# A change to a kernel

A Trainium2 kernel in raw Bass. Each change is traced through the code before it is run; then its result is given, and at the end why.

## The inputs

From the reference program:

~~~python
kernel_name = 'mk_seq_preln_d1_jaxref_r8_46ca5b'
_drawn_inputs = setup_inputs
def setup_inputs(seed: int=0):
    np.random.seed(seed)
    _w = jnp.asarray
    def _L0_attn_setup():
        import jax, jax.numpy as jnp
        import numpy as np
        D_MODEL = 128
        N_HEADS = 16
        D_HIDDEN = 512
        BATCH = 2
        N_CTX = 256
        def _split_heads(t, n_heads):
            B, S, D = t.shape
            return t.reshape(B, S, n_heads, D // n_heads).transpose(0, 2, 1, 3)
        key = jax.random.key(seed)
        ks = jax.random.split(key, 4)
        scale = 0.02
        x = jax.random.normal(ks[0], (BATCH, N_CTX, D_MODEL), dtype=jnp.float32)
        Wk = jax.random.normal(ks[1], (D_MODEL, D_MODEL), dtype=jnp.float32) * scale
        bk = jnp.zeros((D_MODEL,), dtype=jnp.float32)
        Wv = jax.random.normal(ks[2], (D_MODEL, D_HIDDEN), dtype=jnp.float32) * scale
        bv = jnp.zeros((D_HIDDEN,), dtype=jnp.float32)
        Wf = jax.random.normal(ks[3], (D_HIDDEN, D_MODEL), dtype=jnp.float32) * scale
        bf = jnp.zeros((D_MODEL,), dtype=jnp.float32)
        return {'x': x, 'Wk': Wk, 'bk': bk, 'Wv': Wv, 'bv': bv, 'Wf': Wf, 'bf': bf}
    _L0_attn_in = _L0_attn_setup()
    def _L0_ffn_setup():
        import jax, jax.numpy as jnp
        import numpy as np
        B, N, DIM = (2, 256, 128)
        HEADS, DIM_HEAD, EXPERTS = (8, 64, 8)
        SCALE = DIM_HEAD ** (-0.5)
        key = jax.random.key(seed)
        ks = jax.random.split(key, 6)
        dim_inner = HEADS * DIM_HEAD
        return {'x': jax.random.normal(ks[0], (B, N, DIM), jnp.float32), 'w_q': jax.random.normal(ks[1], (DIM, dim_inner), jnp.float32) * 0.02, 'w_k': jax.random.normal(ks[2], (DIM, dim_inner), jnp.float32) * 0.02, 'w_gate': jax.random.normal(ks[3], (DIM, HEADS * EXPERTS), jnp.float32) * 0.02, 'value_experts': jax.random.normal(ks[4], (EXPERTS, HEADS, DIM, DIM_HEAD), jnp.float32) * 0.02, 'output_experts': jax.random.normal(ks[5], (EXPERTS, HEADS, DIM_HEAD, DIM), jnp.float32) * 0.02}
    _L0_ffn_in = _L0_ffn_setup()
    _d = {'L0_attn_x': _L0_attn_in['x'], 'L0_attn_Wk': _L0_attn_in['Wk'], 'L0_attn_bk': _L0_attn_in['bk'], 'L0_attn_Wv': _L0_attn_in['Wv'], 'L0_attn_bv': _L0_attn_in['bv'], 'L0_attn_Wf': _L0_attn_in['Wf'], 'L0_attn_bf': _L0_attn_in['bf'], 'L0_ffn_w_q': _L0_ffn_in['w_q'], 'L0_ffn_w_k': _L0_ffn_in['w_k'], 'L0_ffn_w_gate': _L0_ffn_in['w_gate'], 'L0_ffn_value_experts': _L0_ffn_in['value_experts'], 'L0_ffn_output_experts': _L0_ffn_in['output_experts']}
    _x0 = _d['L0_attn_x']
    _d['L0_attn_x'] = jax.random.normal(jax.random.fold_in(jax.random.key(seed), 1), (8, 512, 128), dtype=_x0.dtype)
    del _x0
    return _d
def setup_inputs(seed=0):
    import zlib
    import numpy as np
    out = dict(_drawn_inputs(seed))
    spreads = {'L0_attn_bk': (0.0, 0.8), 'L0_attn_bv': (0.0, 0.738), 'L0_attn_bf': (0.0, 0.1)}
    factors = {'L0_attn_Wk': 8.0,
     'L0_attn_Wv': 8.0,
     'L0_attn_Wf': 5.086,
     'L0_ffn_w_q': 8.0,
     'L0_ffn_w_k': 8.0,
     'L0_ffn_w_gate': 8.0,
     'L0_ffn_value_experts': 8.0,
     'L0_ffn_output_experts': 8.0}
    for name, (base, spread) in spreads.items():
        noise = np.random.default_rng([zlib.crc32(name.encode()), seed]).standard_normal(out[name].shape)
        drawn = base * np.exp(spread * noise) if base else spread * noise
        out[name] = jnp.asarray(drawn.astype(out[name].dtype))
    for name, factor in factors.items():
        out[name] = (out[name] * factor).astype(out[name].dtype)
    return out
~~~

## The kernel

This version passes the check below. Parts that the changes do not touch are left out, as marked.

~~~python
import concourse.bass as bass
from concourse import mybir
from contextlib import ExitStack
from dataclasses import dataclass
F32 = mybir.dt.float32
F32R = mybir.dt.float32r
BF16 = mybir.dt.bfloat16
U32 = mybir.dt.uint32
ALU = mybir.AluOpType
ACT = mybir.ActivationFunctionType
AX = mybir.AxisListType
B, S, D = 8, 512, 128
P = 128
T = S // P
E = 8
HEADS = {"A": 16, "F": 8}
DV = {"A": 32, "F": 64}
GROUPS = 4
HG = {k: HEADS[k] // GROUPS for k in "AF"}
SPLIT_AT = 2
STAGES = 3
TILES = (((3, 0),), ((1, 0), (0, 256)), ((2, 0),))
EXP_LN = "natural_log_exp_and_others"
UNITS = {k: GROUPS * STAGES * HG[k] for k in "AF"}
NST = GROUPS * STAGES
DH = D // HEADS["A"]
SLICES = T
PARTS = 3
STACK = PARTS * PARTS * DH
KROWS = 96
NEG, POS = -3.0e38, 3.0e38
JUNK = 3
GS = 7
STEPS = {"A": 4, "F": 3}
EPS = 1e-5
SCALE = 0.125
RESTACK = {"A": 2 * PARTS + 1, "F": 2}
SENDS = 12
WRITES = 2 * PARTS
MROWS = {"A": PARTS, "F": 2}
BANK = {("F", "xT", 0): 0, ("F", "gate", 0): 4, ("F", "gmT", 0): 4, ("A", "xT", 0): 0, ("A", "K", 0): 0,
# ... lines 42 to 46 left out
VALUES = [(2 * p + t, e) for p in range(T // 2) for e in range(E) for t in range(2)]
VALUES_AT = {p: range(*r) for p, r in enumerate(((0, 0), (0, 12), (12, 22), (22, T * E)))}
MAX_FROM, NEGATE_AT, TRANSPOSE_AT = 20, 27, 30
N_MAX = 2 * STAGES * HG["F"]
MAX_AT = {MAX_FROM + n: range(N_MAX * n // (T * E - MAX_FROM), N_MAX * (n + 1) // (T * E - MAX_FROM))
          for n in range(T * E - MAX_FROM)}
def choices(n):
    return sum(e > 0 for t, e in VALUES[:n])
TURN = E
def place(phases):
    at, u = {}, 0
    for phase, steps, first, units in phases:
        at.update({(phase, n): [] for n in range(steps)})
        for m in range(units):
            at[phase, first + m * (steps - first) // units].append(u)
            u += 1
    assert u == T * E - TURN
    return at
FIRST_AT = 12
FIRST = {FIRST_AT + n: (n,) for n in range(STAGES * HG["A"])}
OUTPUTS = place([("F", UNITS["F"], 14, 8), ("pre", STAGES * HG["A"], 0, 6), ("A", 3 * STAGES * HG["A"], 0, 10)])
PREP = {"stats": 24, "norm": 26, "xT": 28, "q0": 29, "q_rest": 30, "q1": 31, "q2": 32, "K": 32, "k0": 34, "k_rest": 35,
        "k1": 36, "k2": 37}
HOTS_AT = {("F", 1): 0, ("F", 4): 1, ("A", 0): 2, ("A", 4): 3}
# ... lines 71 to 74 left out
    def count(self, batch, n):
        return max(self.per * batch + n, 0)
def build(nc, x, wk, bk, wv, bv, wf, bf, wq, wkf, wg, ve, oe, ident, consts, out):
    ctx = ExitStack()
    with ctx:
        def sb(name, shape, dt=F32):
            return ctx.enter_context(nc.sbuf_tensor(name, shape, dt))
        def sem(name, per=1):
            return Tally(ctx.enter_context(nc.semaphore(name)), per)
# ... lines 84 to 90 left out
        wf_sb = sb("wf_sb", [P, GROUPS, D])
        hots = sb("hots", [P, 2, E, S], BF16)
        ident_sb = sb("ident_sb", [P, P])
        ident_b = sb("ident_b", [P, P], BF16)
# ... lines 95 to 108 left out
        val = sb("val", [P, T, S])
        osb = sb("osb", [P, GROUPS, S])
        pt = sb("pt", [P, 8, S])
        at = sb("at", [P, 2, S])
        y_sb = at[:, 1]
        gmt = sb("gmt", [64, S], BF16)
        masked = sb("masked", [P, JUNK, S])
# ... lines 116 to 126 left out
        zmax, zlow, zabs, lng = sb("zmax", [P, T * 8]), sb("zlow", [P, T * 8]), sb("zabs", [P, T * 8]), sb("lng", [P, T * 8])
        gflat = osb[:].rearrange("p a b -> p (a b)")
        g_s, g_w = gflat[:, 0:256], gflat[:, 256:512]
        hot = gflat[:, 768:1024].bitcast(U32)
        hot_b = gflat[:, 1024:1152].bitcast(BF16).rearrange("p (t c) -> p t c", c=64)
        ve_raw = oe_sb[:].rearrange("p (e c) d -> p e (c d)", e=E)
        hots_raw = hots[:].rearrange("p a e n -> p (a e n)").bitcast(F32)
        raw = {"wq": hots_raw[:, 0:512], "wkf": hots_raw[:, 512:1024], "wg": hots_raw[:, 1024:1088]}
        rest = xn["F"][:].rearrange("p t d -> p (t d)")
        osb3 = masked[:, 0]
        def part(n):
            return masked[:, n // 2, :].bitcast(BF16)[:, (n % 2) * S:(n % 2) * S + S]
        def by_head(ap):
            return ap.rearrange("p (a e) -> p a e", e=E)
        def bank(name):
            return ctx.enter_context(nc.psum_tensor(name, [P, S], F32))
# ... lines 143 to 146 left out
        parts_d = {n: nc.dram_tensor(f"parts_{n}", (PARTS, DH, HEADS["A"], S), BF16).ap() for n in "qk"}
        zeros_d = nc.dram_tensor("zeros_d", (4, 4096), F32).ap()
        ones_d = nc.dram_tensor("ones_d", (2, 4096), F32).ap()
        onesb_d = nc.dram_tensor("onesb_d", (PARTS, 8192), BF16).ap()
        v_d = nc.dram_tensor("v_d", (T, P, S), F32).ap()
        hot_d = nc.dram_tensor("hot_d", (64, S), BF16).ap()
# ... lines 153 to 157 left out
        def K2(name, a, f):
            return {"A": sem(name + "A", a), "F": sem(name + "F", f)}
# ... lines 160 to 186 left out
        moe1_ready, based, chosen, vf = (
            sem("moe1_ready", T * E), sem("based", T), sem("chosen", choices(T * E)), sem("vf", T))
        hot_out, at_done, at_used = sem("hot_out", 16), sem("at_done", T * E), sem("at_used", T * E)
        hots_in = [sem(f"hots_in{n}", 2 * 2 * 16) for n in range(2)]
        acc_copied, out_ready, y_done, y_out = (
            sem("acc_copied"), sem("out_ready"), sem("y_done"), sem("y_out", 16))
        block = ctx.enter_context(nc.Block())
        @block.sync
        def _(sp):
# ... lines 196 to 210 left out
            def parts_to_dram(a, name):
                first_part, ready = {"q": (0, (q1, q2, q3)), "k": (PARTS, (k1, k2, k3))}[name]
                for m in range(PARTS):
                    sp.wait_ge(ready[m].sem, ready[m].count(a, 1))
                    sp.dma_start(parts_d[name][m].rearrange("d h n -> h d n"), part(first_part + m)
                                 ).then_inc(parts_out.sem, 16)
# ... lines 217 to 252 left out
            def hots_to_dram(f):
                sp.wait_ge(gmt_done.sem, gmt_done.count(f, 1))
                if hots_in[1].count(f, 0):
                    sp.wait_ge(hots_in[1].sem, hots_in[1].count(f, 0))
                sp.dma_start(hot_d, gmt[:]).then_inc(hot_out.sem, 16)
            def layer_a(a):
# ... lines 259 to 273 left out
            def store(f):
                sp.wait_ge(y_done.sem, y_done.count(f, 1))
                sp.dma_start(out[f].rearrange("(t p) d -> p t d", p=P), y_sb.rearrange("p (t d) -> p t d", d=D)
                             ).then_inc(y_out.sem, 16)
# ... lines 278 to 310 left out
        def _(pe):
            mm = nc.tensor.matmul
            banks = [None] * 6
            def mm3(dst, lh, ll, rh, rl):
                mm(dst, lh, rh, start=True, stop=False)
                mm(dst, ll, rh, start=False, stop=False)
                return mm(dst, lh, rl, start=False, stop=True)
            def free(k, name, n, drained):
                i = BANK[(k, name, n)]
                if banks[i] is not None:
                    tally, *count = banks[i]
                    pe.wait_ge(tally.sem, tally.count(*count))
                banks[i] = drained
                return ps_m[i]
            def transposed(k, b):
                dst = free(k, "xT", 0, (xl_done[k], b, 1))
                for t in range(T):
                    pe.wait_ge(ln_xn[k].sem, ln_xn[k].count(b, t + 1))
                    last = nc.tensor.transpose(dst[:, t * P:t * P + P], xn[k][:, t, :], ident_sb[:])
                last.then_inc(xt_ready[k].sem, 1)
            def keys_a(a):
                pe.wait_ge(xl_done["A"].sem, xl_done["A"].count(a, 1))
                dst = free("A", "K", 0, (kf, a, 1))
                mm3(dst[:], wk_h[:], wk_l[:], xh[:], xl[:]).then_inc(k_ready.sem, 1)
            def values_a(a, ts):
                for t in ts:
                    dst = free("A", "V", t, (va, a, t + 1))
                    r = slice(t * P, t * P + P)
                    mm3(dst[:], xh[:, r], xl[:, r], wv_h[:], wv_l[:]).then_inc(v_ready.sem, 1)
# ... lines 340 to 372 left out
            def gates_transposed(f):
                dst = free("F", "gmT", 0, (gmt_done, f, 1))
                pe.wait_ge(gt_ready.sem, gt_ready.count(f, 1))
                for t in range(T):
                    last = nc.tensor.transpose(dst[:].bitcast(BF16)[0:64, t * P:t * P + P], hot_b[:, t, :], ident_b[:])
                last.then_inc(gt_made.sem, 1)
            def score(k, dst, h, rows, cols):
                (l1, l2), (r1, r2) = rows, cols
                if k == "A":
                    return mm(dst, l1[0:KROWS, h, l2], r1[0:KROWS, h, r2], start=True, stop=True)
                mm(dst, l1[0][:, h, l2], r1[0][:, h, r2], start=True, stop=False)
                return mm(dst, l1[1][0:KROWS, h, l2], r1[1][0:KROWS, h, r2], start=False, stop=True)
            Q = {"A": qs, "F": (s1q, s2q)}
            KK = {"A": ks, "F": (s1k, s2k)}
            def tile(n, m=1):
                return slice(n * P, (n + m) * P)
# ... lines 389 to 463 left out
            def product(f, u):
                if u == 0:
                    free("F", "acc", 0, (acc_copied, f, 1))
                pe.wait_ge(at_done.sem, at_done.count(f, u + 1))
                mm(ps_m[1][:], oe_sb[:, u], at[:, u % 2], start=u == 0, stop=u == T * E - 1).then_inc(at_used.sem, 1)
            def outputs(f, phase, n):
                for u in OUTPUTS[phase, n]:
                    if u >= 1:
                        product(f, u - 1)
            def outputs_end(f):
                dst = free("F", "out", 0, (y_done, f, 1))
                pe.wait_ge(acc_copied.sem, acc_copied.count(f, 1))
                for t in range(T):
                    last = nc.tensor.transpose(dst[:, t * P:t * P + P], at[:, 0, t * P:t * P + P], ident_sb[:])
                last.then_inc(out_ready.sem, 1)
            def attention_a(a):
                n_units = STAGES * HG["A"]
                for g in range(2):
                    if g == 0 and a > 0:
                        continue
                    pe.wait_ge(restacked_a[g].sem, restacked_a[g].count(a, 16 * RESTACK["A"]))
                    for n in range(n_units):
                        max_unit("A", a, g, n)
                        if a > 0:
                            outputs(a - 1, "pre", n)
                        if g == 1 and n == n_units // 2 - 1:
                            maxima_transposed("A", a, 0)
                for g in range(GROUPS):
                    if g + 2 < GROUPS:
                        pe.wait_ge(restacked_a[g + 2].sem, restacked_a[g + 2].count(a, 16 * RESTACK["A"]))
                    pe.wait_ge(mrow["A"][g % 2].sem, mrow["A"][g % 2].count(a, 16 * MROWS["A"] * (g // 2 + 1)))
                    for s in range(STAGES):
                        n = g * STAGES + s
                        for j in range(HG["A"]):
                            u = n * HG["A"] + j
                            score_unit("A", a, g, s, j)
                            if g + 2 < GROUPS:
                                max_unit("A", a, g + 2, s * HG["A"] + j)
                            if a > 0 and ("A", u) in OUTPUTS:
                                outputs(a - 1, "A", u)
                            if s == 1 and j == 0 and g + 1 < GROUPS:
                                maxima_transposed("A", a, g + 1)
                            if a + 1 < B and u == PREP["xT"]:
                                transposed("A", a + 1)
                            elif a + 1 < B and u == PREP["K"]:
                                keys_a(a + 1)
                        if n > 0:
                            weigh("A", a, n - 1)
                weigh("A", a, NST - 1)
            def attention_f(f):
                for g in range(GROUPS):
                    if g + 2 < GROUPS:
                        pe.wait_ge(pair_sent[g].sem, pair_sent[g].count(f, 2 * 16 * SENDS))
                    pe.wait_ge(mrow["F"][g % 2].sem, mrow["F"][g % 2].count(f, 16 * MROWS["F"] * (g // 2 + 1)))
                    for s in range(STAGES):
                        n = g * STAGES + s
                        for j in range(HG["F"]):
                            u = n * HG["F"] + j
                            score_unit("F", f, g, s, j)
                            if g + 2 < GROUPS:
                                max_unit("F", f, g + 2, s * HG["F"] + j)
                            outputs(f, "F", u)
                            if f + 1 < B:
                                if u == FIRST_AT:
                                    pe.wait_ge(restacked_a[0].sem, restacked_a[0].count(f + 1, 16 * RESTACK["A"]))
                                for m in FIRST.get(u, ()):
                                    max_unit("A", f + 1, 0, m)
                            if s == 1 and j == 0 and g + 1 < GROUPS:
                                maxima_transposed("F", f, g + 1)
                        if n == 1:
                            pe.wait_ge(vf.sem, vf.count(f, T))
                        if n > 0:
                            weigh("F", f, n - 1)
                weigh("F", f, NST - 1)
            def project_back(a, groups):
# ... lines 539 to 542 left out
                for g in groups:
                    for t in range(T):
                        if g == 0 and t == 0:
                            pe.wait_ge(gelu_done.sem, gelu_done.count(a, 1))
                        elif g == GROUPS - 1:
                            pe.wait_ge(gelu_done.sem, gelu_done.count(a, 2 + t))
                        o = osb3 if g == GROUPS - 1 else osb[:, g]
                        last = mm(dst[:, t * P:t * P + P], o[:, t * P:t * P + P], wf_sb[:, g],
                                  start=g == 0 and t == 0, stop=g == GROUPS - 1 and t == T - 1)
                if groups[-1] == GROUPS - 1:
                    last.then_inc(w_ready.sem, 1)
            def turn(a):
                f, first = a - 1, T * E - TURN
                if a + 1 < B:
                    pe.wait_ge(exp_done["A"].sem, exp_done["A"].count(a, UNITS["A"]))
                    values_a(a + 1, (0, 1))
                if f >= 0:
                    product(f, first - 1)
                    product(f, first)
                project_back(a, (0, 1, 2))
                if f >= 0:
                    product(f, first + 1)
                    product(f, first + 2)
                project_back(a, (3,))
                if a + 1 < B:
                    values_a(a + 1, (2, 3))
                if f >= 0:
                    for u in range(first + 3, T * E - 1):
                        product(f, u)
                transposed("F", a)
# ... lines 573 to 599 left out
        def _(act):
            copy = lambda dst, src: nc.scalar.activation(dst, src, ACT.Copy)
            def x_high(k, b):
                act.wait_ge(xt_ready[k].sem, xt_ready[k].count(b, 1))
                copy(xh[:], ps_m[BANK[(k, "xT", 0)]][:]).then_inc(xh_done[k].sem, 1)
            def q_part0(a):
                act.wait_ge(xt_ready["A"].sem, xt_ready["A"].count(a, 1))
                if a > 0:
                    if den_done["A"].count(a - 1, UNITS["A"]):
                        act.wait_ge(den_done["A"].sem, den_done["A"].count(a - 1, UNITS["A"]))
                copy(part(0), ps_m[BANK[("A", "xT", 0)]][:]).then_inc(q1.sem, 1)
                x_high("A", a)
            def q_part1(a):
                act.wait_ge(q_r.sem, q_r.count(a, 1))
                copy(part(1), rest).then_inc(q2.sem, 1)
            def k_part0(a):
                act.wait_ge(k_ready.sem, k_ready.count(a, 1))
                act.wait_ge(q3.sem, q3.count(a, 1))
                nc.scalar.activation(rest, ps_m[BANK[("A", "K", 0)]][:], ACT.Identity,
                                     bias=bk_sb[:, 0:1]).then_inc(kf.sem, 1)
                act.wait_ge(kf.sem, kf.count(a, 1))
                copy(part(3), rest).then_inc(k1.sem, 1)
            def k_part1(a):
                act.wait_ge(k_r.sem, k_r.count(a, 1))
                copy(part(4), rest).then_inc(k2.sem, 1)
            def values_a(a, ts):
                if a > 0:
                    if pv_done["A"].count(a - 1, NST):
                        act.wait_ge(pv_done["A"].sem, pv_done["A"].count(a - 1, NST))
                for t in ts:
                    act.wait_ge(v_ready.sem, v_ready.count(a, t + 1))
                    copy(val[:, t], ps_m[BANK[("A", "V", t)]][:]).then_inc(va.sem, 1)
# ... lines 632 to 640 left out
            def repeat_hots(f, p):
                if p == 0:
                    act.wait_ge(hot_out.sem, hot_out.count(f, 16))
                if at_done.count(f, max(p - 1, 0) * E):
                    act.wait_ge(at_done.sem, at_done.count(f, max(p - 1, 0) * E))
                for a in range(2):
                    row = hot_d[(2 * p + a) * E:(2 * p + a + 1) * E].rearrange("e n -> (e n)")
                    nc.scalar.dma_start(hots[64 * a:64 * a + 64, p % 2].rearrange("p e n -> p (e n)"),
                                        row.partition_broadcast(64)).then_inc(hots_in[p % 2].sem, 16)
            def sums(k, b, g):
                act.wait_ge(pv_done[k].sem, pv_done[k].count(b, (g + 1) * STAGES))
                if k == "A":
                    if at_done.count(b - 1, (g + 1) * E):
                        act.wait_ge(at_done.sem, at_done.count(b - 1, (g + 1) * E))
                    nc.scalar.activation(osb[:, g], ps_o[g % 2][:], ACT.Identity, bias=bv_sb[:, g:g + 1]
                                         ).then_inc(sums_out[k].sem, 1)
                else:
                    copy(osb[:, g], ps_o[g % 2][:]).then_inc(sums_out[k].sem, 1)
            def denominators(k, b, g, n):
                j, part_ = n // STAGES, n % STAGES
# ... lines 661 to 687 left out
            def attention(k, b):
                n_units = STAGES * HG[k]
                outs = b if k == "F" else b - 1
                for g in range(2):
                    if k == "F" or g == 1 or b == 0:
                        for n in range(n_units):
                            denominators(k, b, g, n)
                            if g == 1 and n == (4 if k == "F" else n_units // 2 - 1):
                                maxima(k, b, 0)
                        logs(k, b, g)
                if k == "F":
                    for sent in pair_sent:
                        act.wait_ge(sent.sem, sent.count(b, 2 * 16 * SENDS))
                for g in range(GROUPS):
                    if g == SPLIT_AT and k == "A" and b == 0:
                        expert_weights_high()
                    for s in range(STAGES):
                        n = g * STAGES + s
                        if outs >= 0 and (k, n) in HOTS_AT:
                            repeat_hots(outs, HOTS_AT[k, n])
                        if n >= 2:
                            act.wait_ge(pv_done[k].sem, pv_done[k].count(b, n - 1))
                        elif k == "A":
                            if pv_done["F"].count(b, 0):
                                act.wait_ge(pv_done["F"].sem, pv_done["F"].count(b, 0))
                        else:
                            act.wait_ge(pv_done["A"].sem, pv_done["A"].count(b, NST))
                        for j in range(HG[k]):
                            u, m = n * HG[k] + j, s * HG[k] + j
                            act.wait_ge(s_ready[k].sem, s_ready[k].count(b, u + 1))
                            c0, c1 = ((0, S), (0, 384), (P, S))[s]
                            nc.scalar.activation(pt[:, (n % 2) * 4 + j, 0:c1 - c0], ps_exp[u % 2][:, c0:c1],
                                                 ACT.Exp).then_inc(exp_done[k].sem, 1)
                            if m > 0 and g + 2 < GROUPS:
                                denominators(k, b, g + 2, m - 1)
                            elif m == 0 and 1 <= g and g + 1 < GROUPS:
                                denominators(k, b, g + 1, n_units - 1)
                                logs(k, b, g + 1)
                            if k == "F" and b + 1 < B:
                                for first in FIRST.get(u - 1, ()):
                                    denominators("A", b + 1, 0, first)
                            if s == 1 and j == 0 and g + 1 < GROUPS:
                                maxima(k, b, g + 1)
                            if k == "A" and b + 1 < B:
                                prepare(b + 1, u)
                        if s == 0 and g > 0:
                            sums(k, b, g - 1)
                if k == "F":
                    sums(k, b, GROUPS - 1)
                    if b + 1 < B:
                        for first in FIRST[NST * HG[k] - 1]:
                            denominators("A", b + 1, 0, first)
                        logs("A", b + 1, 0)
            def turn(a):
                g = GROUPS - 1
                act.wait_ge(sums_out["A"].sem, sums_out["A"].count(a, g))
                nc.scalar.activation(osb[:, 0:g], osb[:, 0:g], ACT.Gelu).then_inc(gelu_done.sem, 1)
                if a + 1 < B:
                    values_a(a + 1, (0, 1))
                act.wait_ge(pv_done["A"].sem, pv_done["A"].count(a, NST))
                if a + 1 < B:
                    act.wait_ge(parts_out.sem, parts_out.count(a + 1, 16 * WRITES))
                for t in range(T):
                    c = slice(t * P, (t + 1) * P)
                    nc.scalar.activation(osb3[:, c], ps_o[g % 2][:, c], ACT.Gelu, bias=bv_sb[:, g:g + 1]
                                         ).then_inc(gelu_done.sem, 1)
                nc.scalar.preload_act_table_set(EXP_LN)
                if a + 1 < B:
                    values_a(a + 1, (2, 3))
                x_high("F", a)
                if a > 0:
                    outputs_end(a - 1)
            def experts(f):
                act.wait_ge(gate_ready.sem, gate_ready.count(f, 1))
                nc.scalar.activation(g_s, ps_m[BANK[("F", "gate", 0)]][:, 0:256], ACT.Exp, scale=-1.0
                                     ).then_inc(gate_exp.sem, 1)
                for u in range(8):
                    act.wait_ge(qk_ready.sem, qk_ready.count(f, u + 1))
                    if u % 2 == 0 and u >= 4:
                        act.wait_ge(pair_sent[u // 2 % 2].sem, pair_sent[u // 2 % 2].count(f, 16 * SENDS))
                    nc.scalar.activation(pt[:, 4 * (u // 2 % 2) + 2 * (u % 2)].bitcast(F32R),
                                         ps_m[BANK[("F", "qk", u)]][:], ACT.Copy,
                                         scale=(SCALE, 1.0)[u % 2]).then_inc(qk_hi.sem, 1)
                    if u % 2 == 1:
                        for n in VALUES_AT[u // 2]:
                            t, e = VALUES[n]
                            if e == 0:
                                act.wait_ge(moe1_ready.sem, moe1_ready.count(f, n + 1))
                                if f + 1 < B:
                                    act.wait_ge(v_out[t].sem, v_out[t].count(f, 16))
                                copy(val[:, t], ps_m[BANK[("F", "moe1", n)]][:]).then_inc(based.sem, 1)
                    if u == 3:
                        act.wait_ge(gt_made.sem, gt_made.count(f, 1))
                        if hot_out.count(f, 0):
                            act.wait_ge(hot_out.sem, hot_out.count(f, 0))
                        copy(gmt[:], ps_m[BANK[("F", "gmT", 0)]][:].bitcast(BF16)[0:64, 0:S]).then_inc(gmt_done.sem, 1)
                        act.wait_ge(zabs_made.sem, zabs_made.count(f, 1))
                        nc.scalar.activation(zabs[:], zabs[:], ACT.Exp, scale=-1.0).then_inc(soft_made.sem, 1)
                        act.wait_ge(soft_made.sem, soft_made.count(f, 1))
                        nc.scalar.activation(zabs[:], zabs[:], ACT.Ln, bias=1.0).then_inc(soft_made.sem, 1)
            def outputs_end(f):
                act.wait_ge(at_used.sem, at_used.count(f, T * E))
                copy(at[:, 0], ps_m[BANK[("F", "acc", 0)]][:]).then_inc(acc_copied.sem, 1)
            def expert_weights_high():
                act.wait_ge(w_in[2].sem, w_in[2].count(0, 16 * 4))
                for dst, name in ((wq_h, "wq"), (wkf_h, "wkf"), (wg_h, "wg")):
                    copy(dst[:], raw[name]).then_inc(split_hi.sem, 1)
                copy(ve_h[:], ve_raw).then_inc(split_hi.sem, 1)
            nc.scalar.preload_act_table_set(EXP_LN)
            act.wait_ge(w_in[0].sem, w_in[0].count(0, 16 * 4))
            copy(wk_h[:], gflat[:, 0:128]).then_inc(split_hi.sem, 1)
            copy(wv_h[:], gflat[:, 128:640]).then_inc(split_hi.sem, 1)
            q_part0(0)
            q_part1(0)
            k_part0(0)
            k_part1(0)
            act.wait_ge(split_lo.sem, split_lo.count(0, 2))
            values_a(0, range(T))
            act.wait_ge(w_in[1].sem, w_in[1].count(0, 16 * 3))
            for b in range(B):
                attention("A", b)
                turn(b)
                experts(b)
                attention("F", b)
            repeat_hots(B - 1, 2)
            repeat_hots(B - 1, 3)
            outputs_end(B - 1)
        @block.gpsimd
        def _(pool):
            tt = nc.gpsimd.tensor_tensor
            def inverse_deviation(k, b):
                pool.wait_ge(ln_ve[k].sem, ln_ve[k].count(b, 1))
                tt(rstd[:], veps[:], half[:], ALU.pow).then_inc(ln_rs[k].sem, 1)
            def residual(a):
                pool.wait_ge(ln_xn["A"].sem, ln_xn["A"].count(a, T))
                if y_done.count(a - 1, 0):
                    pool.wait_ge(y_done.sem, y_done.count(a - 1, 0))
                r = x1[a % 2]
                tt(r[:], x_sb[:], xn["A"][:], ALU.add).then_inc(resid.sem, 1)
                pool.wait_ge(resid.sem, resid.count(a, 1))
                tt(r[:], r[:], bf_sb[:].unsqueeze(1).to_broadcast([P, T, D]), ALU.add).then_inc(resid.sem, 1)
            def attention(k, b):
                for n in range(NST):
                    if k == "A" and b + 1 < B and n * HG["A"] == PREP["stats"]:
                        inverse_deviation("A", b + 1)
                    pool.wait_ge(exp_done[k].sem, exp_done[k].count(b, (n + 1) * HG[k]))
                    s0, m = (n % 2) * 4, 2 if n % STAGES == 2 else 1
                    v = pt[:, s0:s0 + HG[k], 0:m * P].rearrange("p h (m c) -> p h m c", c=P)
                    nc.gpsimd.affine_select(out=v, in_=v, compare_op=ALU.is_ge, fill=0.0, base=0,
                                            pattern=[[0, HG[k]], [0, m], [1, P]], channel_multiplier=-1
                                            ).then_inc(causal[k].sem, 1)
            def gated_values(f):
                for t in range(T):
                    pool.wait_ge(chosen.sem, chosen.count(f, choices((t // 2 + 1) * 2 * E)))
                    v = val[:, t].rearrange("p (h k) -> p h k", k=64)
                    tt(v, v, gmax[:, t * 8:t * 8 + 8].unsqueeze(2).to_broadcast([P, 8, 64]), ALU.mult
                       ).then_inc(vf.sem, 1)
            def last_outputs(f, units):
                for u in units:
                    if u == T * E - TURN:
                        pool.wait_ge(at_done.sem, at_done.count(f, u))
                        pool.wait_ge(hots_in[1].sem, hots_in[1].count(f, 2 * 2 * 16))
                    pool.wait_ge(at_used.sem, at_used.count(f, u - 1))
                    tt(at[:, u % 2], osb[:, u // E], hots[:, u // E % 2, u % E], ALU.mult).then_inc(at_done.sem, 1)
            nc.gpsimd.memset(half[:], -0.5).then_inc(set_p.sem, 1)
            pool.wait_ge(set_p.sem, set_p.count(0, 1))
            inverse_deviation("A", 0)
            nc.gpsimd.memset(s2q[:].bitcast(F32), 0.0).then_inc(set_p.sem, 1)
            nc.gpsimd.memset(s2k[:].bitcast(F32), 0.0).then_inc(set_p.sem, 1)
            pool.wait_ge(set_v.sem, set_v.count(0, 2))
            nc.gpsimd.affine_select(out=mask[:, S - P:S], in_=mask[:, S - P:S], compare_op=ALU.is_ge, fill=NEG,
                                    base=0, pattern=[[-1, P]], channel_multiplier=1).then_inc(set_p.sem, 1)
            pool.wait_ge(w_in[1].sem, w_in[1].count(0, 16 * 3))
            residual(0)
            first = T * E - TURN
            for b in range(B):
                attention("A", b)
                if b > 0:
                    last_outputs(b - 1, range(first, first + 3))
                inverse_deviation("F", b)
                if b > 0:
                    last_outputs(b - 1, range(first + 3, T * E))
                gated_values(b)
                attention("F", b)
                if b + 1 < B:
                    residual(b + 1)
        @block.vector
        def _(dve):
            v = nc.vector
            def statistics(k, b, src):
                for t in range(T):
                    v.bn_stats(st[:, t, :], src[:, t, :]).then_inc(ln_st[k].sem, 1)
                for t in range(T):
                    dve.wait_ge(ln_st[k].sem, ln_st[k].count(b, t + 1))
                    v.bn_aggr(mv[:, t, :], st[:, t, :]).then_inc(ln_mv[k].sem, 1)
                dve.wait_ge(ln_mv[k].sem, ln_mv[k].count(b, T))
                v.tensor_scalar(veps[:], mv[:, :, 1], EPS, None, ALU.add).then_inc(ln_ve[k].sem, 1)
            def normalise(k, b, src):
                dve.wait_ge(ln_rs[k].sem, ln_rs[k].count(b, 1))
                for t in range(T):
                    v.tensor_scalar(xn[k][:, t, :], src[:, t, :], mv[:, t, 0:1], rstd[:, t:t + 1],
                                    ALU.subtract, ALU.mult).then_inc(ln_xn[k].sem, 1)
            def x_low(k, b):
                dve.wait_ge(xh_done[k].sem, xh_done[k].count(b, 1))
                v.tensor_tensor(xl[:], ps_m[BANK[(k, "xT", 0)]][:], xh[:].bitcast(F32), ALU.subtract
                                ).then_inc(xl_done[k].sem, 1)
            def q_rest(a):
                dve.wait_ge(q1.sem, q1.count(a, 1))
                dve.wait_ge(xh_done["A"].sem, xh_done["A"].count(a, 1))
                v.tensor_tensor(rest, ps_m[BANK[("A", "xT", 0)]][:], part(0), ALU.subtract).then_inc(q_r.sem, 1)
                x_low("A", a)
            def q_part2(a):
                dve.wait_ge(q2.sem, q2.count(a, 1))
                v.tensor_tensor(part(2), rest, part(1), ALU.subtract).then_inc(q3.sem, 1)
            def k_rest(a):
                dve.wait_ge(k1.sem, k1.count(a, 1))
                v.tensor_tensor(rest, rest, part(3), ALU.subtract).then_inc(k_r.sem, 1)
            def k_part2(a):
                dve.wait_ge(k2.sem, k2.count(a, 1))
                v.tensor_tensor(part(5), rest, part(4), ALU.subtract).then_inc(k3.sem, 1)
            def prepare(a, u):
                if u == PREP["stats"]:
                    dve.wait_ge(x_in.sem, x_in.count(a, 16))
                    statistics("A", a, x_sb)
                elif u == PREP["norm"]:
                    if resid.count(a - 1, 2):
                        dve.wait_ge(resid.sem, resid.count(a - 1, 2))
                    normalise("A", a, x_sb)
                elif u == PREP["q_rest"]:
                    q_rest(a)
                elif u == PREP["q2"]:
                    q_part2(a)
                elif u == PREP["k_rest"]:
                    k_rest(a)
                elif u == PREP["k2"]:
                    k_part2(a)
            def max_unit(k, b, g, n):
                j, part_ = n // STAGES, n % STAGES
                u = g * STAGES * HG[k] + n
                if u >= JUNK:
                    dve.wait_ge(den_done[k].sem, den_done[k].count(b, u - JUNK + 1))
                elif k == "F":
                    dve.wait_ge(w_ready.sem, w_ready.count(b, 1))
                    if b + 1 < B:
                        dve.wait_ge(parts_out.sem, parts_out.count(b + 1, 16 * WRITES))
                elif b > 0:
                    if den_done["F"].count(b, 0):
                        dve.wait_ge(den_done["F"].sem, den_done["F"].count(b, 0))
                else:
                    dve.wait_ge(parts_out.sem, parts_out.count(0, 16 * WRITES))
                dve.wait_ge(max_ready[k].sem, max_ready[k].count(b, u + 1))
                src = ps_max[u % 2]
                for t, c0 in TILES[part_]:
                    w = (t + 1) * P
                    last = v.tensor_tensor_reduce(out=masked[:, u % JUNK, c0:c0 + w], in0=src[:, c0:c0 + w],
                                                  in1=mask[:, S - w:S], scale=-1.0, scalar=POS, op0=ALU.add, op1=ALU.min,
                                                  accum_out=low[:, g % 2, 4 * j + t:4 * j + t + 1])
                last.then_inc(max_done[k].sem, 1)
            def negate(k, b, g):
                c = 4 * HG[k]
                r = nm_r[:, g % 2, 0:c]
                dve.wait_ge(max_done[k].sem, max_done[k].count(b, (g + 1) * STAGES * HG[k]))
                dve.wait_ge(ln_done[k].sem, ln_done[k].count(b, g + 1))
                if t_ready[k].count(b, g - 1):
                    dve.wait_ge(t_ready[k].sem, t_ready[k].count(b, g - 1))
                v.tensor_tensor(r, low[:, g % 2, 0:c], lnd[:, g % 2, 0:c], ALU.subtract).then_inc(neg_step[k].sem, 1)
                done = STEPS[k] * g + 1
                dve.wait_ge(neg_step[k].sem, neg_step[k].count(b, done))
                if k == "A":
                    a = [nm_a[:, g % 2, 16 * n:16 * n + 16] for n in range(PARTS)]
                    v.tensor_copy(a[0], r).then_inc(neg_step[k].sem, 1)
                    dve.wait_ge(neg_step[k].sem, neg_step[k].count(b, done + 1))
                    v.tensor_tensor(r, r, a[0], ALU.subtract).then_inc(neg_step[k].sem, 1)
                    dve.wait_ge(neg_step[k].sem, neg_step[k].count(b, done + 2))
                    v.tensor_copy(a[1], r).then_inc(neg_step[k].sem, 1)
                    dve.wait_ge(neg_step[k].sem, neg_step[k].count(b, done + 3))
                    v.tensor_tensor(a[2], r, a[1], ALU.subtract).then_inc(neg_ready[k].sem, 1)
                else:
                    a = [nm_f[:, g % 2, 8 * n:8 * n + 8] for n in range(2)]
                    dve.wait_ge(lng_made.sem, lng_made.count(b, 1))
                    v.tensor_tensor(r, r, lng[:, c * g:c * g + c], ALU.add).then_inc(neg_step[k].sem, 1)
                    dve.wait_ge(neg_step[k].sem, neg_step[k].count(b, done + 1))
                    v.tensor_copy(a[0].bitcast(F32R), r).then_inc(neg_step[k].sem, 1)
                    dve.wait_ge(neg_step[k].sem, neg_step[k].count(b, done + 2))
                    v.tensor_tensor(a[1].bitcast(F32R), r, a[0], ALU.subtract).then_inc(neg_ready[k].sem, 1)
            def choose(f, u):
                if u >= 2:
                    dve.wait_ge(at_used.sem, at_used.count(f, u - 1))
                else:
                    if y_out.count(f, 0):
                        dve.wait_ge(y_out.sem, y_out.count(f, 0))
                if u % E == 0:
                    p = u // E
                    dve.wait_ge(hots_in[p % 2].sem, hots_in[p % 2].count(f, 2 * 16 * (p // 2 + 1)))
                    dve.wait_ge(sums_out["F"].sem, sums_out["F"].count(f, p + 1))
                v.tensor_tensor(at[:, u % 2], osb[:, u // E], hots[:, u // E % 2, u % E], ALU.mult
                                ).then_inc(at_done.sem, 1)
            def outputs(f, phase, n):
                for u in OUTPUTS[phase, n]:
                    choose(f, u)
            def outputs_end(f):
                dve.wait_ge(out_ready.sem, out_ready.count(f, 1))
                v.tensor_tensor(y_sb, ps_m[BANK[("F", "out", 0)]][:],
                                x1[f % 2][:].rearrange("p t d -> p (t d)"), ALU.add).then_inc(y_done.sem, 1)
            def attention_a(a):
                n_units = STAGES * HG["A"]
                if a > 0:
                    negate("A", a, 0)
                for g in range(2):
                    if g == 0 and a > 0:
                        continue
                    for n in range(n_units):
                        max_unit("A", a, g, n)
                        if a > 0:
                            outputs(a - 1, "pre", n)
                        elif g == 1 and n == 2:
                            negate("A", 0, 0)
                for g in range(GROUPS):
                    if g == SPLIT_AT and a == 0:
                        expert_weights_low()
                    for s in range(STAGES):
                        for j in range(HG["A"]):
                            u, m = (g * STAGES + s) * HG["A"] + j, s * HG["A"] + j
                            if g + 2 < GROUPS:
                                max_unit("A", a, g + 2, m)
                            if a > 0 and ("A", u) in OUTPUTS:
                                outputs(a - 1, "A", u)
                            if m == 1 and g + 1 < GROUPS:
                                negate("A", a, g + 1)
                            if a + 1 < B:
                                prepare(a + 1, u)
            def attention_f(f):
                for g in range(GROUPS):
                    for s in range(STAGES):
                        for j in range(HG["F"]):
                            u, m = (g * STAGES + s) * HG["F"] + j, s * HG["F"] + j
                            if g + 2 < GROUPS:
                                max_unit("F", f, g + 2, m)
                            outputs(f, "F", u)
                            if f + 1 < B:
                                for first in FIRST.get(u, ()):
                                    max_unit("A", f + 1, 0, first)
                            if m == 1 and g + 1 < GROUPS:
                                negate("F", f, g + 1)
            def gate_ops(f):
                def step(n, ins):
                    ins.then_inc(gate_step.sem, 1)
                def after(n):
                    dve.wait_ge(gate_step.sem, gate_step.count(f, n))
                dve.wait_ge(gate_exp.sem, gate_exp.count(f, 1))
                dve.wait_ge(gate_ready.sem, gate_ready.count(f, 1))
                v.tensor_reduce(zmax[:], by_head(ps_m[BANK[("F", "gate", 0)]][:, 0:256]), AX.X, ALU.max
                                ).then_inc(gate_exp.sem, 1)
                step(1, v.tensor_scalar(g_w, g_s, 1.0, None, ALU.add))
                yield
                after(1)
                step(2, v.reciprocal(g_s, g_w))
                yield
                after(2)
                step(3, v.tensor_reduce(gmax[:], by_head(g_s), AX.X, ALU.max))
                yield
                after(3)
                step(4, v.tensor_tensor(by_head(g_w), by_head(g_s), gmax[:].unsqueeze(2).to_broadcast([P, T * 8, E]),
                                        ALU.is_ge))
                yield
                after(4)
                step(5, v.tensor_tensor(by_head(g_w), by_head(g_w), rank[:].unsqueeze(1).to_broadcast([P, T * 8, E]),
                                        ALU.mult))
                yield
                after(5)
                step(6, v.tensor_reduce(wmax[:], by_head(g_w), AX.X, ALU.max))
                yield
                after(6)
                step(7, v.tensor_tensor(by_head(hot), by_head(g_w), wmax[:].unsqueeze(2).to_broadcast([P, T * 8, E]),
                                        ALU.is_equal))
                yield
                after(7)
                v.tensor_copy(hot_b, hot.rearrange("p (t c) -> p t c", c=64)).then_inc(gt_ready.sem, 1)
                yield
            def log_gates(f):
                dve.wait_ge(gate_exp.sem, gate_exp.count(f, 2))
                v.tensor_scalar(zlow[:], zmax[:], 0.0, None, ALU.min).then_inc(low_gate.sem, 1)
                dve.wait_ge(low_gate.sem, low_gate.count(f, 1))
                v.scalar_tensor_tensor(out=zabs[:], in0=zlow[:], scalar=-2.0, in1=zmax[:], op0=ALU.mult,
                                       op1=ALU.add).then_inc(zabs_made.sem, 1)
            def log_gates_end(f):
                dve.wait_ge(soft_made.sem, soft_made.count(f, 2))
                v.tensor_tensor(lng[:].rearrange("p (h t) -> p h t", t=T),
                                zlow[:].rearrange("p (t h) -> p h t", t=T),
                                zabs[:].rearrange("p (t h) -> p h t", t=T), ALU.subtract).then_inc(lng_made.sem, 1)
            def experts(f):
                dve.wait_ge(x1_done.sem, x1_done.count(f, 1))
                statistics("F", f, x1[f % 2])
                normalise("F", f, x1[f % 2])
                x_low("F", f)
                gates = gate_ops(f)
                for u in range(8):
                    dve.wait_ge(qk_hi.sem, qk_hi.count(f, u + 1))
                    hi = pt[:, 4 * (u // 2 % 2) + 2 * (u % 2)]
                    lo = pt[:, 4 * (u // 2 % 2) + 2 * (u % 2) + 1]
                    v.scalar_tensor_tensor(out=lo.bitcast(F32R), in0=ps_m[BANK[("F", "qk", u)]][:],
                                           scalar=(SCALE, 1.0)[u % 2], in1=hi, op0=ALU.mult, op1=ALU.subtract
                                           ).then_inc(qk_lo.sem, 1)
                    if u == 0 and f > 0:
                        outputs_end(f - 1)
                    if u < 4:
                        next(gates)
                        next(gates)
                    if u == 0:
                        log_gates(f)
                    elif u == 5:
                        log_gates_end(f)
                    if u % 2 == 1:
                        expert_values(f, u // 2)
            def expert_values(f, pair):
                for n in VALUES_AT[pair]:
                    t, e = VALUES[n]
                    if e > 0:
                        dve.wait_ge(moe1_ready.sem, moe1_ready.count(f, n + 1))
                        if e == 1:
                            dve.wait_ge(based.sem, based.count(f, t + 1))
                        else:
                            dve.wait_ge(chosen.sem, chosen.count(f, choices(n - 1)))
                        pick = by_head(hot[:, t * 64:t * 64 + 64])[:, :, e:e + 1].to_broadcast([P, 8, 64])
                        v.copy_predicated(val[:, t].rearrange("p (h k) -> p h k", k=64), pick,
                                          ps_m[BANK[("F", "moe1", n)]][:].rearrange("p (h k) -> p h k", k=64)
                                          ).then_inc(chosen.sem, 1)
                    for u in MAX_AT.get(n, ()):
                        g, m = divmod(u, STAGES * HG["F"])
                        max_unit("F", f, g, m)
                    if n == NEGATE_AT:
                        negate("F", f, 0)
            def first_layer(a):
                dve.wait_ge(w_ready.sem, w_ready.count(a, 1))
                dve.wait_ge(resid.sem, resid.count(a, 2))
                r = x1[a % 2][:].rearrange("p t d -> p (t d)")
                v.tensor_tensor(r, ps_m[BANK[("A", "W", 0)]][:], r, ALU.add).then_inc(x1_done.sem, 1)
            def low_half(n, hi, lo, raw):
                dve.wait_ge(split_hi.sem, split_hi.count(0, n + 1))
                v.tensor_tensor(lo[:], raw, hi[:].bitcast(F32), ALU.subtract).then_inc(split_lo.sem, 1)
            def expert_weights_low():
                dve.wait_ge(w_in[2].sem, w_in[2].count(0, 16 * 4))
                for n, (hi, lo, name) in enumerate(((wq_h, wq_l, "wq"), (wkf_h, wkf_l, "wkf"), (wg_h, wg_l, "wg"))):
                    low_half(2 + n, hi, lo, raw[name])
                low_half(5, ve_h, ve_l, ve_raw)
            v.memset(nm_f[:], 0.0).then_inc(set_v.sem, 1)
            v.memset(mask[:], 0.0).then_inc(set_v.sem, 1)
            for e in range(E):
                v.memset(rank[:, e:e + 1], float(E - e))
            v.memset(s1q[:].bitcast(F32), 0.0).then_inc(set_v.sem, 1)
            dve.wait_ge(x_in.sem, x_in.count(0, 16))
            statistics("A", 0, x_sb)
            normalise("A", 0, x_sb)
            dve.wait_ge(w_in[0].sem, w_in[0].count(0, 16 * 4))
            v.tensor_copy(ident_b[:], ident_sb[:]).then_inc(set_v.sem, 1)
            low_half(0, wk_h, wk_l, gflat[:, 0:128])
            low_half(1, wv_h, wv_l, gflat[:, 128:640])
            q_rest(0)
            q_part2(0)
            k_rest(0)
            k_part2(0)
            for b in range(B):
                attention_a(b)
                first_layer(b)
                experts(b)
                attention_f(b)
            for u in range(E, T * E):
                choose(B - 1, u)
            outputs_end(B - 1)
_NAMES = ["x", "wk", "bk", "wv", "bv", "wf", "bf", "wq", "wkf", "wg", "ve", "oe", "ident", "consts"]
def kernel(L0_attn_x, L0_attn_Wk, L0_attn_bk, L0_attn_Wv, L0_attn_bv, L0_attn_Wf, L0_attn_bf,
           L0_ffn_w_q, L0_ffn_w_k, L0_ffn_w_gate, L0_ffn_value_experts, L0_ffn_output_experts):
    import numpy as np
    import concourse.bacc as bacc
    from concourse.bass_utils import run_bass_kernel_spmd
    ve = np.transpose(np.asarray(L0_ffn_value_experts), (2, 0, 1, 3)).reshape(P, E * S)
    oe = np.asarray(L0_ffn_output_experts).reshape(E, 4, P, D).transpose(2, 1, 0, 3).reshape(P, 4 * E * D)
    bv = np.asarray(L0_attn_bv).reshape(GROUPS, P).T
    wf = np.asarray(L0_attn_Wf).reshape(GROUPS, P, D).transpose(1, 0, 2).reshape(P, GROUPS * D)
    consts = np.ones((9, 4096), np.float32)
    consts[5:9] = 0.0
    consts[2:5] = np.full((3, 4096), 0x3F803F80, np.uint32).view(np.float32)
    values = [L0_attn_x, L0_attn_Wk, L0_attn_bk, L0_attn_Wv, bv, wf, L0_attn_bf, L0_ffn_w_q,
              L0_ffn_w_k, L0_ffn_w_gate, ve, oe, np.eye(P, dtype=np.float32), consts]
    nc = bacc.Bacc("TRN2", target_bir_lowering=False, num_devices=1)
    arrays, args = {}, []
    for name, a in zip(_NAMES, values):
        a = np.ascontiguousarray(a)
        arrays[f"in_{name}"] = a
        args.append(nc.dram_tensor(f"in_{name}", a.shape, mybir.dt.from_np(a.dtype), kind="ExternalInput").ap())
    out = nc.dram_tensor("out_0", (B, S, D), F32, kind="ExternalOutput").ap()
    build(nc, *args, out)
    r = run_bass_kernel_spmd(nc, [arrays], core_ids=[0])
    return r.results[0]["out_0"]
~~~

## The check

Each version is built for the chip and then run in the instruction-level simulator with its race detector on. The run must end, and the outputs must be finite and agree with the reference within bounds. A version can fail by a data race, a semaphore race, a deadlock, NaN or inf, wrong values, a read of memory that it has not written, or a refusal by the build. The simulator fills memory that was never written with NaN and refuses most reads of bytes that still belong to an earlier tile. The race detector takes semaphore waits and drains, with what follows from them, as order. Queue order serves between TensorE's matmuls and transposes, except in the row-tile case below; on another engine it does not order a compute instruction's write after an earlier compute instruction's read, whatever the distance. It also counts as data races, when nothing orders them, two engines on one PSUM bank and 32-partition quadrant, reads included; two matmuls from different row tiles of one tiling mode into one bank and quadrant; and two Pool instructions in which different Q7 cores both read or both write the same 16 partitions, the cores being counted from each operand's start partition. A wait on an engine's compute instruction covers its earlier compute instructions. Most reads of SBUF or PSUM bytes last written under another tensor's name are refused, padding included.

## Change 1, to the kernel above

~~~diff
--- before.py
+++ after.py
@@ -842,13 +842,6 @@
                     v = val[:, t].rearrange("p (h k) -> p h k", k=64)
                     tt(v, v, gmax[:, t * 8:t * 8 + 8].unsqueeze(2).to_broadcast([P, 8, 64]), ALU.mult
                        ).then_inc(vf.sem, 1)
-            def last_outputs(f, units):
-                for u in units:
-                    if u == T * E - TURN:
-                        pool.wait_ge(at_done.sem, at_done.count(f, u))
-                        pool.wait_ge(hots_in[1].sem, hots_in[1].count(f, 2 * 2 * 16))
-                    pool.wait_ge(at_used.sem, at_used.count(f, u - 1))
-                    tt(at[:, u % 2], osb[:, u // E], hots[:, u // E % 2, u % E], ALU.mult).then_inc(at_done.sem, 1)
             nc.gpsimd.memset(half[:], -0.5).then_inc(set_p.sem, 1)
             pool.wait_ge(set_p.sem, set_p.count(0, 1))
             inverse_deviation("A", 0)
@@ -859,14 +852,9 @@
                                     base=0, pattern=[[-1, P]], channel_multiplier=1).then_inc(set_p.sem, 1)
             pool.wait_ge(w_in[1].sem, w_in[1].count(0, 16 * 3))
             residual(0)
-            first = T * E - TURN
             for b in range(B):
                 attention("A", b)
-                if b > 0:
-                    last_outputs(b - 1, range(first, first + 3))
                 inverse_deviation("F", b)
-                if b > 0:
-                    last_outputs(b - 1, range(first + 3, T * E))
                 gated_values(b)
                 attention("F", b)
                 if b + 1 < B:
@@ -1079,7 +1067,13 @@
                 dve.wait_ge(x1_done.sem, x1_done.count(f, 1))
                 statistics("F", f, x1[f % 2])
                 normalise("F", f, x1[f % 2])
+                if f > 0:
+                    for u in range(T * E - TURN + 3, T * E - 2):
+                        choose(f - 1, u)
                 x_low("F", f)
+                if f > 0:
+                    for u in range(T * E - 2, T * E):
+                        choose(f - 1, u)
                 gates = gate_ops(f)
                 for u in range(8):
                     dve.wait_ge(qk_hi.sem, qk_hi.count(f, u + 1))
@@ -1146,8 +1140,12 @@
             q_part2(0)
             k_rest(0)
             k_part2(0)
+            first = T * E - TURN
             for b in range(B):
                 attention_a(b)
+                if b > 0:
+                    for u in range(first, first + 3):
+                        choose(b - 1, u)
                 first_layer(b)
                 experts(b)
                 attention_f(b)
~~~

### Trace

1. Hunks in order.
 - Hunk 1 deletes Pool's `last_outputs`, which wrote `at[:, u % 2]`, read `osb` and `hots`, incremented `at_done`, and waited on `at_done`, `hots_in[1]` and `at_used`.
 - Hunk 2 deletes its two calls: units 24 to 26 before `inverse_deviation("F", b)`, and 27 to 31 after it.
 - Hunk 3 adds to DVE's `experts(f)`: `choose(f - 1, u)` for u = 27 to 29 between `normalise` and `x_low`, and for u = 30 and 31 after `x_low`.
 - Hunk 4 adds `choose(b - 1, u)` on DVE for u = 24 to 26, between `attention_a(b)` and `first_layer(b)`.
 No buffer or semaphore is new.

2. Are the unit numbers complete? T * E = 32, TURN = 8, first = 24. `OUTPUTS` places 8 + 6 + 10 = 24 units, 0 to 23, on DVE. Hunk 4 gives 24, 25, 26. Hunk 3 gives range(27, 30) and range(30, 32). All 32 are produced in ascending order by one engine, so `at_done` (per 32) still counts the right unit. The last batch keeps its own loop, `range(E, T * E)`.

3. Operands of `choose`: `at`, `osb` and `hots` are all SBUF, and this same DVE instruction already serves units 0 to 23. Its shape is [128, 512] in each operand. Legal.

4. The removed Pool waits.
 - `at_done.count(f, 24)` ordered Pool behind DVE. With both on DVE, writes to one `at` slot are separated by the `at_used` wait anyway.
 - `hots_in[1].count(f, 64)`: in `choose`, u = 24 gives p = 3 and waits `count(f, 2 * 16 * (3 // 2 + 1))` = 64. Same value.
 - `at_used.count(f, u - 1)` appears in `choose` for u >= 2. Same value.
 - `choose` also waits `sums_out["F"].count(f, 4)` at u = 24, which the previous attention_f supplies.
 Does any remaining Pool work lean on the lost waits? `inverse_deviation("F", b)` waits `ln_ve`, which follows DVE's earlier `normalise`, the last reader of `rstd`. `gated_values` waits `chosen`. `residual` waits `ln_xn` and `y_done`. None of them touches `at` or `hots`.

5. Can `osb[:, 3]` be overwritten before the later reads? In `sums`, ACT writes `osb[:, g]` only for g = 0 to 2 in A. The gelu covers `osb[:, 0:g]` with g = 3, and the last group goes to `osb3`, in `masked`. `gate_ops` uses gflat 0:512 and 768:1152, that is `osb[:, 0]`, `osb[:, 1]` and the start of `osb[:, 2]`. Slot 3 stays intact until attention F's group 3. `hots` slot 1 is refilled only by the next f's `repeat_hots`, after an `at_done` wait. Closed.

6. Progress of units 24 to 26, taking b = 1, f = 0.
 - choose(0, 24) waits at_used >= 23, that is product 22. PE's `outputs` issues product(u - 1) when it reaches unit 23, so product 22 is inside attention_a(1).
 - choose(0, 25) waits 24, product 23. PE's `turn(1)` issues it after `values_a(2, (0, 1))`, which depends on ACT's `exp_done`, not on this DVE position.
 - choose(0, 26) waits 25, product 24, which needs at_done >= 25, given by choose 24.
 - PE then runs `project_back(1, (0, 1, 2))`, product 25 (at_done 26), product 26 (at_done 27), and `project_back(1, (3,))`, whose end increments `w_ready`. Four setup lines of `project_back` are left out.
 - DVE's `first_layer(1)` waits `w_ready`. Everything PE needs from DVE before that is at_done 27, which choose 26 has supplied. No cycle here.

7. Progress of units 27 to 29. DVE runs `statistics("F", 1, ...)`. Pool, after attention("A", 1), is directly at `inverse_deviation("F", 1)`, and supplies `ln_rs`. `normalise` increments `ln_xn["F"]` four times.
 - choose 27 waits at_used 26, product 25: done.
 - choose 28 waits 27, product 26: done.
 - choose 29 waits 28, product 27. PE issues that after `values_a(2, (2, 3))`; it needs at_done 28, given by choose 27.
 After choose 29, at_done stands at 30.

8. Now `x_low("F", 1)`, which precedes choose 30. It begins `dve.wait_ge(xh_done[k].sem, xh_done[k].count(b, 1))`, value 2. The increment comes from ACT's `x_high("F", 1)`, which begins `act.wait_ge(xt_ready[k].sem, xt_ready[k].count(b, 1))`, value 2. That comes from PE's `transposed("F", 1)`, `last.then_inc(xt_ready[k].sem, 1)`.
 Where is that transpose in PE's order? `turn` reads:
 `for u in range(first + 3, T * E - 1):` / `product(f, u)` / `transposed("F", a)`.
 The range is 27, 28, 29, 30. So product(0, 30) precedes the transpose.

9. What does product(0, 30) wait for? `pe.wait_ge(at_done.sem, at_done.count(f, u + 1))` = 31. The increments so far are choose 0 to 29, that is 30. The 31st belongs to choose(0, 30), placed after `x_low`. Does another engine increment `at_done`? Pool's increment was removed by hunk 1, and the only printed one left is in `choose`. An extra one elsewhere would contradict the per-32 count settled in step 2.

10. Could the waits be satisfied by an earlier batch? The counts are cumulative. Batch 0 leaves xt_ready["F"] = 1 and xh_done["F"] = 1, while batch 1 needs 2 in each. The left-out PE lines after `transposed("F", a)` in `turn` come later on the same instruction stream and cannot release product 30. The A-layer semaphores are separate objects through `K2`.
 The cycle is therefore: DVE in x_low waits for ACT's x_high; ACT waits for PE's transpose; PE is held in front of product 30 for at_done 31; that needs choose 30, behind x_low on DVE.

11. Was it closed before? Pool issued units 27 to 31 independently of `x_low`, needing only `at_used`, so product 30 was served while DVE waited. The split after unit 29 on DVE is one unit too early for PE's order.

12. Is any race met first? Batch 0 runs no added `choose`. In batch 1, choose 24 to 29 write `at` slots 0 and 1 behind `at_used` waits that cover the matmul reading the same slot two units earlier, and read `osb` and `hots` behind `sums_out` and `hots_in`. No PSUM access is added.

13. Forecast: the cycle of steps 8 to 10 holds on every schedule, at b = 1, with DVE, ACT and PE all waiting and Pool soon after on `chosen`. No data race or bad value is found ahead of it. The run should stop in a deadlock.

Verdict before the run: it deadlocks (chance of passing: 2 in 100).

### Result

The version deadlocked.

~~~text
DeadlockException: Deadlock detected!
simulate(): machine quiescent with 33 timeline(s) still parked — deadlock:
  core 0 I-12383: parked on SemWait { wait: SyncWait { sync_type: semaphore, id: 201, ant_name: Some("chosen"), wait_mode: sem_ge_imm, wait_value: Some(42), wait_reg: None }, receive_overhead_ns: 35 }
  core 0 I-13703: parked on SemWait { wait: SyncWait { sync_type: semaphore, id: 123, ant_name: Some("xh_doneF"), wait_mode: sem_ge_imm, wait_value: Some(2), wait_reg: None }, receive_overhead_ns: 7 }
[cut]
~~~

## Trying a fix

Steps 8 to 10 found this. The `xh_doneF` wait for 2 is DVE's `x_low("F", 1)`. The `chosen` wait for 42, 28 + 14, is Pool's `gated_values(1)` at t = 0, a follower. Unit 30 must be chosen before `x_low`.

~~~diff
--- before.py
+++ after.py
@@ -1069,9 +1069,9 @@
                 normalise("F", f, x1[f % 2])
                 if f > 0:
-                    for u in range(T * E - TURN + 3, T * E - 2):
+                    for u in range(T * E - TURN + 3, T * E - 1):
                         choose(f - 1, u)
                 x_low("F", f)
                 if f > 0:
-                    for u in range(T * E - 2, T * E):
+                    for u in range(T * E - 1, T * E):
                         choose(f - 1, u)
                 gates = gate_ops(f)
~~~

Unit 30 waits for `at_used` 30 - 1 = 29, so for product 28, which needs only unit 28. Its increment brings `at_done` to 31, and product 30 can precede the transpose. Unit 31 waits for product 29, also before the transpose. No count, buffer or unit order changes. The remaining risk is a left-out PE line or an ordering that Pool's removed waits supplied; the printed readers of `at`, `osb` and `hots` look covered. Chance of passing: 92 in 100.

The patched version passed the check.

The pass confirms that unit 30 ahead of `x_low` ends the deadlock and that the checker finds no race in the moved work; the patched version was not run on a chip. It cures the fault and keeps all units on DVE. "must be chosen before `x_low`" is too strong: PE could instead issue product 30 after `transposed("F", a)`, which no run tried.

## Why change 1 failed

Each engine runs its waits in the order of its own code, so a unit that PE needs before the transpose cannot stand on DVE behind a wait that the transpose leads to. The code gives this rule. The Trainium skill's page on debugging hangs names unsatisfiable semaphore waits as a cause, so a chip would hang too (not run). Before the change, Pool's own queue made the last units, independently of DVE's wait in `x_low`.

The trace in hindsight. Steps 8 to 10 decided it, and they hold: the place of the transpose, the missing increment and the circle through `x_low`. The message bears out step 13 on Pool. Step 6 noted left-out lines of `project_back`, and step 10 the left-out end of `turn`; neither is needed for the cycle. The pass of the patched version settles that units 24 to 30 on DVE ahead of `x_low` do not deadlock and that the added `choose` calls raise no race in the checker.

To carry over. When work moves from one engine's queue into another's between existing waits, list, for each wait it now stands behind, what the awaited engine must finish first in its own order, and check that none of that needs the moved work. Test the split point of a moved loop unit by unit against the consumer's loop bound.
